# A change to a kernel

A Trainium2 kernel in raw Bass. Each change is traced through the code before it is run; then its result is given, and at the end why.

## The inputs

The reference program's inputs, by name, type and shape:

~~~text
x: float32 [16, 128, 256]
ctx_2048: float32 [16, 128, 256]
mask_Bx1xSxS_fk0: float32 [16, 1, 128, 128]
g_xattn: float32 [2]
g_ffn: float32 [2]
L0_xattn_theta_w: float32 [64, 128]
L0_xattn_theta_b: float32 [64]
L0_xattn_phi_w: float32 [64, 128]
L0_xattn_phi_b: float32 [64]
L0_xattn_g_w: float32 [64, 128]
L0_xattn_g_b: float32 [64]
L0_xattn_ln_gamma: float32 [64, 256]
L0_xattn_ln_beta: float32 [64, 256]
L0_xattn_out_w: float32 [128, 64]
L0_xattn_out_b: float32 [128]
L0_ffn_gate_w: float32 [64, 256]
L0_ffn_w_gate: float32 [64, 256, 176]
L0_ffn_w_up: float32 [64, 256, 176]
L0_ffn_w_down: float32 [64, 176, 256]
L0_ffn_sw_gate: float32 [256, 352]
L0_ffn_sw_up: float32 [256, 352]
L0_ffn_sw_down: float32 [352, 256]
L1_xattn_Wq: float32 [256, 256]
L1_xattn_Wk: float32 [256, 256]
L1_xattn_Wv: float32 [256, 256]
L1_xattn_Wo: float32 [256, 256]
L1_xattn_gate: float32 [1, 32, 1, 1]
L1_ffn_gate_weight: float32 [8, 256]
L1_ffn_w1: float32 [8, 256, 256]
L1_ffn_w2: float32 [8, 256, 256]
~~~

## The kernel

This version passes the check below. Parts that the changes do not touch are left out, as marked.

~~~python
import concourse.bass as bass
from concourse import mybir
from contextlib import ExitStack
import numpy as np
F32 = mybir.dt.float32
BF16 = mybir.dt.bfloat16
U32 = mybir.dt.uint32
I32 = mybir.dt.int32
ACT = mybir.ActivationFunctionType
ALU = mybir.AluOpType
AX = mybir.AxisListType
P = 128
B, S, H = 16, 128, 256
TOK = B * S
HC = H // P
# ... lines 16 to 23 left out
E2, CAP2 = 8, 320
SLOTS2 = E2 * CAP2
CH2 = [(0, 128), (128, 128), (256, 64)]
# ... lines 27 to 32 left out
class Count:
    def __init__(self):
        self.n = 0
    def one(self):
        self.n += 1
        return 1
    def restart(self):
        n, self.n = self.n, 0
        return n
# ... lines 42 to 47 left out
    for _ in range(3):
# ... lines 49 to 54 left out
def build(nc, x, ctx, ctxT, mask, gates, theta_w, theta_b, phi_w, phi_b, g_w, g_b, gamma, beta, out_w, out_b,
# ... lines 56 to 58 left out
    rows2 = nc.dram_tensor("rows2", [SLOTS2, H], F32, kind="Internal").ap()
    youts = nc.dram_tensor("youts", [SLOTS2 + 1, H], F32, kind="Internal").ap()
    with ExitStack() as whole:
        def sb(name, shape, dt=F32, where=whole):
            return where.enter_context(nc.sbuf_tensor(name, shape, dt))
        def sem(name):
            return whole.enter_context(nc.semaphore(name))
        pb = [whole.enter_context(nc.psum_tensor(f"bank{i}", [P, 512], F32)) for i in range(8)]
        X = sb("X", [P, B, H])
        idn = sb("idn", [P, P])
        upr = sb("upr", [P, P], BF16)
        ones_b = sb("ones_b", [P, P], BF16)
        tanh_g = sb("tanh_g", [P, 4])
# ... lines 72 to 78 left out
        slot_g = sb("slot_g", [P, B], U32)
        wt2 = sb("wt2", [P, B])
        dve_done, pool_done = sem("dve_done"), sem("pool_done")
# ... lines 82 to 89 left out
        with ExitStack() as ph:
# ... lines 91 to 126 left out
            before = sb("before", [P, W1 + 1, E1], BF16, where=ph)
# ... lines 128 to 138 left out
            with nc.Block() as block:
                @block.sync
                def _(sp):
# ... lines 142 to 177 left out
                def _(pool):
                    gp, did = nc.gpsimd, Count()
# ... lines 180 to 202 left out
                            pool.sem_inc(s["h_ready"], 1)
# ... lines 204 to 206 left out
                def _(act):
                    sc = nc.scalar
# ... lines 209 to 236 left out
                def _(dve):
# ... lines 238 to 255 left out
                    with dve.Fori(0, NIT) as it:
# ... lines 257 to 284 left out
                        for p in range(W1):
# ... lines 286 to 290 left out
                            v.scalar_tensor_tensor(st2[:, p, 1:2], st2[:, p, 0:1], st2[:, p, 0:1], st2[:, p, 1:2], ALU.mult, ALU.add).then_inc(dve_done, did.one())
                            dve.wait_ge(dve_done, did.n)
                            dve.sem_inc(s["st2_ready"], 1)
                        for p in range(W1):
# ... lines 295 to 299 left out
                            v.tensor_scalar(mvv[0:LAT, p:p + 1], mvv[0:LAT, p:p + 1], -1.0, EPS, ALU.mult, ALU.add).then_inc(dve_done, did.one())
# ... lines 301 to 306 left out
                        for p in range(W1):
                            dve.wait_ge(s["w_ready"], it * W1 + p + 1)
                            xb = X[:, bass.ds(it * W1 + p, 1), :]
                            v.scalar_tensor_tensor(xn[p][:, :], bank_b[p][:, 0:H], ob[:, 0:1], CX[:, bass.ds(it * W1 + p, 1), :].rearrange("p a h -> p (a h)"), ALU.add, ALU.add).then_inc(dve_done, did.one())
                            dve.wait_ge(dve_done, did.n)
                            v.scalar_tensor_tensor(xb.rearrange("p a h -> p (a h)"), xn[p][:, :], tanh_g[:, 0:1], xb.rearrange("p a h -> p (a h)"), ALU.mult, ALU.add).then_inc(dve_done, did.one())
# ... lines 313 to 322 left out
                        for p in range(W1):
                            dve.wait_ge(s["lg_ready"], it * W1 + p + 1)
                            v.tensor_reduce(nmax[:, p, 0:1], bank_b[p][:, 448:512], axis=AX.X, op=ALU.max, negate=True).then_inc(dve_done, did.one())
                            dve.wait_ge(dve_done, did.n)
                            dve.sem_inc(s["lnm_ready"], 1)
                        for p in range(W1):
# ... lines 329 to 342 left out
                            v.tensor_reduce(mf[:, :], eq[:, :, :].rearrange("p k e -> p e k"), axis=AX.X, op=ALU.add).then_inc(dve_done, did.one())
# ... lines 344 to 347 left out
                            v.tensor_tensor(before[:, p + 1, :], before[:, p, :], mb[:, p, :], ALU.add).then_inc(dve_done, did.one())
# ... lines 349 to 367 left out
                        for p in range(W1):
                            dve.wait_ge(s["ix_ready"], it * W1 + p + 1)
                            v.tensor_tensor(idx1f[:, :], idx1f[:, :], bank_b[p][:, 384:400], ALU.add).then_inc(dve_done, did.one())
# ... lines 371 to 373 left out
                        for p in range(W1):
                            dve.wait_ge(s["dn_ready"], it * W1 + p + 1)
                            xb = X[:, bass.ds(it * W1 + p, 1), :].rearrange("p a h -> p (a h)")
                            v.scalar_tensor_tensor(xb, bank_a[p][:, 0:H], tanh_g[:, 2:3], xb, ALU.mult, ALU.add).then_inc(dve_done, did.one())
# ... lines 378 to 380 left out
                        dve.sem_inc(dve_done, -did.restart())
# ... lines 382 to 384 left out
                    dve.sem_inc(dve_done, -did.restart())
                @block.tensor
                def _(pe):
# ... lines 388 to 390 left out
                    with pe.Fori(0, NIT) as it:
# ... lines 392 to 421 left out
                        for p in range(W1):
                            pe.wait_ge(s["h_ready"], it * W1 + p + 1)
                            t.matmul(bank_b[p][:, 0:H], ow[:, :], hh[p][:, :], start=True, stop=True).then_inc(s["w_ready"], 1)
                        for p in range(W1):
# ... lines 426 to 428 left out
                            last.then_inc(s["xt_ready"], 1)
# ... lines 430 to 459 left out
        with ExitStack() as ph:
# ... lines 461 to 469 left out
            slots_in = [sem(f"slots_in{q}") for q in range(2)]
            names = ["slots_free", "st_ready", "xsT_sb", "ug_ready", "silu_ready", "hm_ready", "ht_ready", "hT_sb", "y_ready", "y_taken"]
            s = {n: sem("e_" + n) for n in names}
            with nc.Block() as block:
                @block.sync
                def _(sp):
                    sp.dma_start(qrt[:, :], quarter).then_inc(consts_in, 16)
                    with sp.Fori(1, N2 // R2) as it:
                        for r in range(R2):
                            sp.wait_ge(experts_free, (it - 1) * R2 + r + 1)
                            sp.dma_start(wgu_sb[r][:, :, :, :], w_gu[:, bass.ds((it * R2 + r) * 4, 4), :, :]).then_inc(experts_in[r], 16)
                            sp.dma_start(wd_sb[r][:, :, :, :], w_d[:, bass.ds((it * R2 + r) * 4, 4), :, :]).then_inc(experts_in[r], 16)
                @block.gpsimd
                def _(pool):
                    gp, did = nc.gpsimd, Count()
                    for _ in range(2):
                        pool.sem_inc(s["slots_free"], 1)
                    with pool.Fori(0, N2 // R2) as it:
                        for r in range(R2):
                            q = r % 2
                            pool.wait_ge(s["slots_free"], it * R2 + r + 1)
                            gp.tensor_copy(idxc[q][:, :], idx1[:, bass.ds(it * R2 + r, 1)]).then_inc(pool_done, did.one())
                            pool.wait_ge(pool_done, did.n)
                            pool.indirect_dma_start(xs[q][:, :], None, rows1, bass.IndirectOffsetOnAxis(ap=idxc[q][:, :], axis=0),
                                                    bounds_check=TOK, oob_is_err=False).then_inc(slots_in[q], 16)
                        pool.wait_ge(pool_done, did.n)
                        pool.sem_inc(pool_done, -did.restart())
                @block.scalar
                def _(act):
                    sc = nc.scalar
                    with act.Fori(0, N2 // R2) as it:
                        for r in range(R2):
                            q, n = r % 2, it * R2 + r + 1
                            act.wait_ge(s["st_ready"], n)
                            sc.activation(xsT[q][:, :, :], pb[q][:, 0:H], ACT.Copy).then_inc(s["xsT_sb"], 1)
                            act.wait_ge(s["ug_ready"], n)
                            sc.activation(hm[q][:, :], pb[2 + q][:, 0:I1], ACT.Silu).then_inc(s["silu_ready"], 1)
                            act.wait_ge(s["ht_ready"], n)
                            sc.activation(hT[q][:, :, :], pb[4 + q][0:I1H, 0:2 * P], ACT.Copy).then_inc(s["hT_sb"], 1)
                @block.vector
                def _(dve):
                    v, did = nc.vector, Count()
                    dve.wait_ge(consts_in, 16 * 18)
                    with dve.Fori(0, N2 // R2) as it:
                        for r in range(R2):
                            q, n = r % 2, it * R2 + r + 1
                            dve.wait_ge(slots_in[q], it * 32 + (r // 2 + 1) * 16)
                            v.tensor_tensor(w4[:, q, :], xs[q][:, bass.ds(H + (it * R2 + r) * 4, 4)], qrt[:, :], ALU.mult).then_inc(dve_done, did.one())
                            dve.wait_ge(dve_done, did.n)
                            v.tensor_reduce(ws[:, q:q + 1], w4[:, q, :], axis=AX.X, op=ALU.add).then_inc(dve_done, did.one())
# ... lines 520 to 523 left out
                            v.tensor_tensor(hm[q][:, :], hm[q][:, :], pb[2 + q][:, I1:2 * I1], ALU.mult).then_inc(dve_done, did.one())
                            dve.wait_ge(dve_done, did.n)
                            dve.sem_inc(s["hm_ready"], 1)
                            dve.wait_ge(s["y_ready"], n)
                            v.tensor_scalar(yy[q][:, :], pb[6 + q][:, 0:H], ws[:, q:q + 1], None, ALU.mult).then_inc(dve_done, did.one())
                            dve.wait_ge(dve_done, did.n)
                            for k in range(3):
                                part = parts[:, bass.ds(it * R2 + r, 1), k, :].rearrange("p a h -> p (a h)")
# ... lines 532 to 538 left out
                        dve.sem_inc(dve_done, -did.restart())
                @block.tensor
                def _(pe):
                    t = nc.tensor
                    with pe.Fori(0, N2 // R2) as it:
                        for r in range(R2):
                            q, n = r % 2, it * R2 + r + 1
                            pe.wait_ge(slots_in[q], it * 32 + (r // 2 + 1) * 16)
                            for c in range(HC):
                                last = t.transpose(pb[q][:, c * P:(c + 1) * P], xs[q][:, c * P:(c + 1) * P], idn[:, :])
# ... lines 549 to 551 left out
                            for c in range(HC):
                                for e in range(4):
                                    last = t.matmul(pb[2 + q][32 * e:32 * e + 32, 0:2 * I1], xsT[q][:, c, 32 * e:32 * e + 32],
                                                    wgu_sb[r][:, e, c, :], start=c == 0, stop=c == HC - 1)
                            last.then_inc(s["ug_ready"], 1)
                            pe.wait_ge(s["hm_ready"], n)
                            for c in range(2):
                                last = t.transpose(pb[4 + q][0:I1H, c * P:(c + 1) * P], hm[q][:, c * I1H:(c + 1) * I1H], idn[:, :])
                            last.then_inc(s["ht_ready"], 1)
                            pe.wait_ge(s["hT_sb"], n)
                            for c in range(2):
                                for e in range(4):
                                    last = t.matmul(pb[6 + q][32 * e:32 * e + 32, 0:H], hT[q][:, c, 32 * e:32 * e + 32],
                                                    wd_sb[r][:, e, c, :], start=c == 0, stop=c == 1)
                            last.then_inc(s["y_ready"], 1)
# ... lines 567 to 572 stand in the diff
            g2w = sb("g2w", [P, HC, E2], where=ph)
            cosv, sinv = (sb(n, [P, HD], where=ph) for n in ("cosv", "sinv"))
            grp = sb("grp", [P, 4], where=ph)
            hg = sb("hg", [P, NH], where=ph)
            iota_t = sb("iota_t", [P, P], where=ph)
            onehot = sb("onehot", [P, N2, P], BF16, where=ph)
            cT = [sb(f"cT{p}", [P, HC, P], where=ph) for p in range(2)]
            mk = [sb(f"mk{p}", [P, P], where=ph) for p in range(2)]
            xn = sb("xc", [P, H], where=ph)
            xT = sb("xcT", [P, H + E2], where=ph)
            qk = sb("qk", [P, 2, NH, HD], where=ph)
# ... lines 584 to 605 left out
            i8 = sb("i8c", [P, 8], U32, where=ph)
            sm = sb("sm", [P, 16], where=ph)
            e8, m8, c8, pe8, n8 = (sb(n, [P, E2], where=ph) for n in ("e8", "m8", "c8", "pe8", "n8"))
            m8b = sb("m8b", [P, E2], BF16, where=ph)
            before2 = sb("before2", [P, E2], BF16, where=ph)
            sl = [sb(f"sl{p}", [P, 1], U32, where=ph) for p in range(2)]
# ... lines 612 to 618 left out
            s = {n: sem("c_" + n) for n in names}
            ctx_in = [sem(f"ctx_in{p}") for p in range(2)]
            xn4_out = [sem(f"xn4_out{p}") for p in range(2)]
            kd_in = [sem(f"kd_in{p}") for p in range(2)]
            score = pb[0:4]
            trp, otb, mb_ = pb[4], pb[5:7], pb[7]
# ... lines 625 to 630 left out
            with nc.Block() as block:
                @block.sync
                def _(sp):
# ... lines 634 to 637 left out
                    sp.dma_start(hg[:, :], hgate.rearrange("(a n) -> a n", a=1).to_broadcast([P, NH])).then_inc(consts_in, 16)
                    for p in range(2):
                        sp.sem_inc(s["cin_free"], 1)
                    def load(b, p):
                        sp.wait_ge(s["cin_free"], b + 1)
                        sp.dma_start(cT[p][:, :, :], ctxT[bass.ds(b, 1), :, :, :].rearrange("a p c t -> p (a c) t")).then_inc(ctx_in[p], 16)
                        sp.dma_start(mk[p][:, :], mask[bass.ds(b, 1), :, :].rearrange("a p k -> p (a k)")).then_inc(ctx_in[p], 16)
                    def spread_keys(b, p):
                        for a in (1, 0):
                            sp.wait_ge(s["kb_ready"], b * 2 + 2 - a)
                            for g in range(4):
# ... lines 649 to 654 stand in the diff
                        load(it * 2, 0)
                        spread_keys(it * 2 - 1, 1)
                        load(it * 2 + 1, 1)
                        spread_keys(it * 2, 0)
                    spread_keys(B - 1, 1)
                @block.gpsimd
                def _(pool):
                    gp, did = nc.gpsimd, Count()
                    gp.iota(iota_t[:, :], [[1, P]], base=0, channel_multiplier=0, allow_small_or_imprecise_dtypes=True).then_inc(pool_done, did.one())
                    for p in range(2):
                        for a in range(2):
                            gp.memset(vv[p][a][:, :, :], 0.0).then_inc(pool_done, did.one())
                    pool.wait_ge(pool_done, did.n)
                    for p in range(2):
                        for a in range(2):
                            gp.memset(vv[p][a][:, :, HD:HD + 1], 1.0).then_inc(pool_done, did.one())
# ... lines 671 to 674 left out
                    def which_slots():
                        for j in range(N2):
                            gp.tensor_scalar(onehot[:, j, :], iota_t[:, :], idx1f[:, j:j + 1], None, ALU.is_equal).then_inc(pool_done, did.one())
                        pool.wait_ge(pool_done, did.n)
                        gp.tensor_scalar(iota_t[:, :], iota_t[:, :], float(P), None, ALU.add).then_inc(pool_done, did.one())
                        pool.wait_ge(pool_done, did.n)
                        pool.sem_inc(s["one_ready"], 1)
                    def rope(b):
# ... lines 683 to 686 left out
                        gp.tensor_tensor(r4[:, :, 0:hf], q4[:, :, hf:HD], sinv[:, 0:hf].unsqueeze(1).to_broadcast([P, 2 * NH, hf]), ALU.mult).then_inc(pool_done, did.one())
                        gp.tensor_tensor(r4[:, :, hf:HD], q4[:, :, 0:hf], sinv[:, hf:HD].unsqueeze(1).to_broadcast([P, 2 * NH, hf]), ALU.mult).then_inc(pool_done, did.one())
                        pool.wait_ge(pool_done, did.n)
                        gp.tensor_tensor(q4, q4, cosv[:, :].unsqueeze(1).to_broadcast([P, 2 * NH, HD]), ALU.mult).then_inc(pool_done, did.one())
                        pool.wait_ge(pool_done, did.n)
                        gp.tensor_tensor(q4, q4, r4, ALU.add).then_inc(pool_done, did.one())
                        pool.wait_ge(pool_done, did.n)
                        pool.sem_inc(s["rope_ready"], 1)
                    def keys(b, a, spread):
# ... lines 696 to 702 left out
                        for c in range(HC):
                            gp.tensor_tensor(kb[a][:, c, :, :], kT[:, a, c, :].unsqueeze(1).to_broadcast([P, 4, P]),
# ... lines 705 to 707 left out
                    def scatter(b, p):
                        pool.wait_ge(s["sl_ready"], b + 1)
                        pool.sem_inc(pool_passed, 1)
                        pool.indirect_dma_start(rows2, bass.IndirectOffsetOnAxis(ap=sl[p][:, :], axis=0), xn4[p][:, :], None,
# ... lines 712 to 736 left out
                    pool.sem_inc(pool_done, -did.restart())
                    with pool.Fori(*LOOP) as b:
# ... lines 739 to 741 left out
                        pool.sem_inc(pool_done, -did.restart())
# ... lines 743 to 745 left out
                    pool.sem_inc(pool_done, -did.restart())
                @block.scalar
                def _(act):
                    sc = nc.scalar
                    act.wait_ge(consts_in, CONSTS3)
                    sc.activation(hg[:, :], hg[:, :], ACT.Tanh).then_inc(hgate_made, 1)
                    act.wait_ge(s["buffers_made"], 1)
                    def hook(k, b, p, has1, end1, end2):
                        if end2 and k == 2:
                            act.wait_ge(s["x4T_ready"], b - 1)
                            sc.activation(x4T[:, :, :], mb_[:, 0:H], ACT.Copy).then_inc(s["x4T_sb"], 1)
                        if end2 and k == 5:
                            act.wait_ge(s["ln_ready"], b - 1)
                            sc.activation(e8[:, :], c8[:, :], ACT.Exp, bias=sm[:, 0:1], accum_out=sm[:, 1:2]).then_inc(s["e8_ready"], 1)
# ... lines 760 to 764 left out
                        if has1 and k == 7:
                            act.wait_ge(s["qk_ready"], b + 2)
                            sc.activation(qk[:, :, :, :], mb_[:, :], ACT.Copy).then_inc(s["qk_sb"], 1)
                        if has1 and k == 8:
                            act.wait_ge(s["ka_ready"], b + 2)
                            sc.activation(ak[:, :], mb_[:, 0:H], ACT.Copy)
                            sc.activation(vv[1 - p][1][:, :, 0:HD], mb_[:, H:2 * H].rearrange("p (h d) -> p h d", d=HD), ACT.Copy).then_inc(s["ka_sb"], 1)
                        if has1 and k == 9:
                            act.wait_ge(s["v_ready"], b + 2)
                            sc.activation(vv[1 - p][0][:, :, 0:HD], mb_[:, 0:H].rearrange("p (h d) -> p h d", d=HD), ACT.Copy)
                            sc.activation(kT[:, 1, :, :], mb_[:, H:2 * H], ACT.Copy).then_inc(s["v_sb"], 1)
                        if has1 and k == 10:
                            act.wait_ge(s["qkT_ready"], b + 2)
                            sc.activation(qT[1 - p][:, :, :], mb_[:, 0:H], ACT.Copy, scale=float(HD) ** -0.5)
                            sc.activation(kT[:, 0, :, :], mb_[:, H:2 * H], ACT.Copy).then_inc(s["qkT_sb"], 1)
                        if end1 and k == 11:
                            act.wait_ge(s["aT_ready"], b)
                            sc.activation(atT[:, :, :], mb_[:, 0:H], ACT.Copy).then_inc(s["aT_sb"], 1)
                    def evacuate(b, w):
                        if w < NM:
                            act.wait_ge(s["tr_ready"], b * U + w + 1)
                            sc.activation(prT[w % 2][:, :, :], trp[:, :], ACT.Copy).then_inc(s["evac_main"], 1)
                    def outputs(b, w):
                        act.wait_ge(s["ot_ready"], b * 4 + w // 4 + 1)
                        sc.activation(ots[w // 4 % 2][:, :, :], otb[w // 4 % 2][:, :], ACT.Copy).then_inc(s["ot_sb"], 1)
# ... lines 790 to 820 left out
                def _(dve):
# ... lines 822 to 833 left out
                    def normalise(i, a, done, count, dst, src):
# ... lines 835 to 840 left out
                        if i == 2:
                            v.tensor_scalar(w, mv[:, a, 1:2], EPS, None, ALU.add).then_inc(done, count.one())
                        if i == 3:
                            v.tensor_scalar(t.bitcast(I32), w.bitcast(I32), 1, None, ALU.arith_shift_right).then_inc(done, count.one())
                        if i == 4:
                            v.tensor_scalar(y.bitcast(I32), t.bitcast(I32), -1.0, float(RSQRT_MAGIC), ALU.mult, ALU.add).then_inc(done, count.one())
# ... lines 847 to 850 left out
                        if i in (7, 10, 13):
                            v.scalar_tensor_tensor(y, half, 1.5, y, ALU.add, ALU.mult).then_inc(done, count.one())
                        if i == 14:
                            v.tensor_scalar(dst, src, mv[:, a, 0:1], y, ALU.subtract, ALU.mult).then_inc(done, count.one())
                    def combined(b, slot):
                        if slot == 4:
                            dve.wait_ge(s["comb_ready"], b + 1)
                            v.scalar_tensor_tensor(batch(b), mb_[:, 0:H], tanh_g[:, 2:3], batch(b), ALU.mult, ALU.add).then_inc(s["norm_done"], norm.one())
# ... lines 859 to 870 left out
                    def attended(b, slot):
# ... lines 872 to 881 left out
                        if slot == 25:
                            dve.wait_ge(s["att_done"], att.n)
                            v.tensor_tensor(at[:, :, :], at[:, :, :], at2[:, :, :], ALU.add).then_inc(s["att_done"], att.one())
                            dve.wait_ge(s["att_done"], att.n)
                            dve.sem_inc(s["at_ready"], 1)
                    def projected(b, slot):
                        if slot == 40:
                            dve.wait_ge(s["wo_ready"], b + 1)
                            v.scalar_tensor_tensor(batch(b), mb_[:, 0:H], tanh_g[:, 1:2], batch(b), ALU.mult, ALU.add).then_inc(s["end_done"], end.one())
# ... lines 891 to 894 left out
                    def routed(b, p, slot):
# ... lines 896 to 903 left out
                        if slot == 12:
                            dve.wait_ge(s["lg_ready"], b + 1)
                            v.tensor_copy(c8[:, :], mb_[:, 0:E2]).then_inc(s["end_done"], end.one())
# ... lines 907 to 916 left out
                        if slot == 16:
                            dve.wait_ge(s["end_done"], end.n)
                            v.tensor_scalar(m8[:, :], iota_e[:, 0:E2], sm[:, 2:3], None, ALU.is_equal).then_inc(s["end_done"], end.one())
# ... lines 920 to 928 left out
                        if slot == 21:
                            dve.wait_ge(s["xcT_sb"], b + 4)
                            v.tensor_tensor(n8[:, :], xT[:, H:H + E2], m8[:, :], ALU.mult).then_inc(s["end_done"], end.one())
                            v.tensor_tensor(before2[:, :], before2[:, :], m8b[:, :], ALU.add).then_inc(s["end_done"], end.one())
                        if slot == 23:
                            dve.wait_ge(s["end_done"], end.n)
                            v.tensor_reduce(sm[:, 4:5], pe8[:, :], axis=AX.X, op=ALU.add).then_inc(s["end_done"], end.one())
                            v.tensor_reduce(sm[:, 5:6], n8[:, :], axis=AX.X, op=ALU.add).then_inc(s["end_done"], end.one())
                        if slot == 24:
                            dve.wait_ge(s["end_done"], end.n)
                            v.tensor_scalar(sm[:, 6:7], sm[:, 5:6], float(CAP2), None, ALU.is_le).then_inc(s["end_done"], end.one())
                            v.scalar_tensor_tensor(sm[:, 8:9], sm[:, 2:3], float(CAP2), sm[:, 5:6], ALU.mult, ALU.add).then_inc(s["end_done"], end.one())
                        if slot == 26:
                            dve.wait_ge(s["end_done"], end.n)
                            v.tensor_tensor(wt2[:, bass.ds(b, 1)], sm[:, 4:5], sm[:, 6:7], ALU.mult).then_inc(s["end_done"], end.one())
                            v.tensor_scalar(sm[:, 7:8], sm[:, 6:7], -SKIP, SKIP - 1.0, ALU.mult, ALU.add).then_inc(s["end_done"], end.one())
                        if slot == 27:
                            dve.wait_ge(s["end_done"], end.n)
                            v.tensor_tensor(sm[:, 8:9], sm[:, 8:9], sm[:, 7:8], ALU.add).then_inc(s["end_done"], end.one())
                        if slot == 28:
                            dve.wait_ge(s["end_done"], end.n)
                            v.tensor_copy(sl[p][:, :], sm[:, 8:9]).then_inc(s["end_done"], end.one())
                            v.tensor_scalar(slot_g[:, bass.ds(b, 1)], sm[:, 8:9], float(SLOTS2), None, ALU.min).then_inc(s["end_done"], end.one())
# ... lines 952 to 967 left out
                    def outputs(b, w):
                        a, half = w // 8, w // 4 % 2
                        dve.wait_ge(s["ob_ready"], b * 4 + w // 4 + 1)
                        v.tensor_copy(oa[:, a, 16 * half:16 * half + 16, :], otb[w // 4 % 2][:, :].rearrange("p (h d) -> p h d", d=32)[:, :, 0:HD + 1]).then_inc(s["o_taken"], 1)
                    def turn(b, p, loads, has1, end1, end2, first=False):
                        dve.wait_ge(dve_done, did.n)
                        for u in range(U):
                            dve.wait_ge(s["sc_ready"], b * U + u + 1)
                            sp4 = score[u % 4][:, :].rearrange("p (h t) -> p h t", h=4)
                            if u < NM:
                                v.tensor_tensor(sp4, sp4, mk[p][:, :].unsqueeze(1).to_broadcast([P, 4, P]), ALU.add).then_inc(dve_done, did.one())
# ... lines 979 to 982 left out
                            v.tensor_reduce(nm[:, u % 4, :], sp4, axis=AX.X, op=ALU.max, negate=True).then_inc(s["nm_ready"], 1)
# ... lines 984 to 998 left out
                    def restart():
                        for done, count in ((dve_done, did), (s["norm_done"], norm), (s["end_done"], end), (s["att_done"], att)):
                            dve.wait_ge(done, count.n)
                            dve.sem_inc(done, -count.restart())
# ... lines 1003 to 1022 left out
                def _(pe):
# ... lines 1024 to 1107 left out
                    def transposes(b, w, first=False):
                        pe.wait_ge(s["p_ready"], b * U + w + 1)
                        if w == 0 and not first:
                            pe.wait_ge(s["evac_ad"], b * NM)
                        if 1 <= w <= NM:
                            pe.wait_ge(s["evac_main"], b * NM + w)
                        if w > NM:
                            pe.wait_ge(s["evac_ad"], b * NM + w - NM)
                        for h in range(4):
                            last = t.transpose(trp[:, h * P:(h + 1) * P], pr[w % 4][:, h, :], idn[:, :])
                        last.then_inc(s["tr_ready"], 1)
# ... lines 1119 to 1130 left out
                    def outputs(b, w):
                        pe.wait_ge(s["ot_sb"], b * 4 + w // 4 + 1)
                        for k in range(4):
                            last = t.transpose(otb[w // 4 % 2][:, k * P:(k + 1) * P], ots[w // 4 % 2][:, k, :], idn[:, :])
                        last.then_inc(s["ob_ready"], 1)
                    def turn(b, p, loads, spread, has1, has2, end1, end2, first=False):
                        pe.wait_ge(kd_in[p], spread)
                        for u in range(U):
# ... lines 1139 to 1151 left out
                            if u in (0, 4) and not first:
                                outputs(b - 1, 8 + u)
                            if u in (8, 12):
                                outputs(b, u - 8)
# ... lines 1156 to 1163 left out
                    with pe.Fori(*LOOP) as b:
                        turn(b, 0, b * 16 + 32, b * 64 + 128, True, True, True, True)
                        turn(b + 1, 1, b * 16 + 64, b * 64 + 128, True, True, True, True)
                    for b, has1, has2, end1, end2 in LASTS:
                        turn(b, b % 2, 32 * ((b + 1) // 2 + 1), 128 * (b // 2 + 1), has1, has2, end1, end2)
                    for w in (14, 15):
                        transposes(B - 1, w)
                        values(B - 1, 1, w - 1)
                    values(B - 1, 1, 15)
                    outputs(B - 1, 8)
                    outputs(B - 1, 12)
# ... lines 1175 to 1209 stand in the diff
                    for q in range(2):
                        act.sem_inc(y_out[q], 32)
                    with act.Fori(0, E2 // 2) as it:
                        for q in range(2):
# ... lines 1214 to 1242 stand in the diff
                        pool.wait_ge(pool_done, did.n)
                        pool.sem_inc(pool_done, -did.restart())
# ... lines 1245 to 1301 stand in the diff
    from concourse.bass_utils import run_bass_kernel_spmd
    import ml_dtypes
    g = {k: np.asarray(v) for k, v in a.items()}
    f = np.float32
    inv = 1.0 / 10000.0 ** (np.arange(0, HD, 2, dtype=f) / HD)
    emb = np.outer(np.arange(S, dtype=f), inv)
    emb = np.concatenate([emb, emb], -1)
    cosv, sinv = np.cos(emb).astype(f), np.sin(emb).astype(f)
    sinv[:, :HD // 2] *= -1
    rows = np.arange(P)
    wgu = np.concatenate([g["L0_ffn_w_gate"], g["L0_ffn_w_up"]], -1)
    ins = {
        "x": g["x"].transpose(1, 0, 2), "ctx": g["ctx_2048"].transpose(1, 0, 2),
        "ctxT": g["ctx_2048"].transpose(0, 2, 1).reshape(B, HC, P, S).transpose(0, 2, 1, 3),
# ... lines 1316 to 1330 left out
        "gate2_w": g["L1_ffn_gate_weight"].T.reshape(HC, P, E2).transpose(1, 0, 2),
        "w1": g["L1_ffn_w1"].reshape(E2, HC, P, H).transpose(2, 0, 1, 3),
        "w2": g["L1_ffn_w2"].reshape(E2, HC, P, H).transpose(2, 0, 1, 3),
        "ident": np.eye(P, dtype=f), "upper": np.triu(np.ones((P, P), f)).astype(ml_dtypes.bfloat16),
        "cos": cosv, "sin": sinv,
        "group": (rows[:, None] % 32 // 8 == np.arange(4)).astype(f),
        "quarter": (rows[:, None] // 32 == np.arange(4)).astype(f),
# ... lines 1338 to 1343 left out
    args.append(nc.dram_tensor("out_x", (P, B, H), _mb.dt.float32, kind="ExternalOutput").ap())
# ... lines 1345 to 1347 left out
~~~

## The check

Each version is built for the chip and then run in the instruction-level simulator with its race detector on. The run must end, and the outputs must be finite and agree with the reference within bounds. A version can fail by a data race, a semaphore race, a deadlock, NaN or inf, wrong values, a read of memory that it has not written, or a refusal by the build. The simulator fills memory that was never written with NaN and refuses most reads of bytes that still belong to an earlier tile.

## Change 1, to the kernel above

~~~diff
--- before.py
+++ after.py
@@ -567,6 +567,10 @@
                             pe.wait_ge(s["y_taken"], n)
                             pe.sem_inc(experts_free, 1)
         phase12.close()
+        phase34 = ExitStack()
+        w1s = [sb(f"w1s{q}", [P, HC, H], where=phase34) for q in range(2)]
+        w2s = [sb(f"w2s{q}", [P, HC, H], where=phase34) for q in range(2)]
+        w1_in, w2_in = [sem(f"w1_in{q}") for q in range(2)], [sem(f"w2_in{q}") for q in range(2)]
         with ExitStack() as ph:
             wq = sb("wq", [P, HC, 3 * H], where=ph)
             wo_sb = sb("wo_sb", [P, HC, H], where=ph)
@@ -649,6 +653,9 @@
                                 sp.dma_start(kd[p][a][32 * g:32 * g + 32, :, 4 * g:4 * g + 4, :], kb[a][32 * g:32 * g + 32, :, :, :]).then_inc(kd_in[p], 16)
                     load(0, 0)
                     load(1, 1)
+                    for q in range(2):
+                        sp.dma_start(w1s[q][:, :, :], w1[:, q, :, :]).then_inc(w1_in[q], 16)
+                        sp.dma_start(w2s[q][:, :, :], w2[:, q, :, :]).then_inc(w2_in[q], 16)
                     sp.wait_ge(s["kd_zero"], 4)
                     spread_keys(0, 0)
                     with sp.Fori(1, B // 2) as it:
@@ -1175,35 +1182,38 @@
                     for b, has1, has2, end1, end2 in ENDS:
                         for k in range(U):
                             hook(k, b, b % 2, 0, has1, has2, end1, end2)
+        NY = 8
         with ExitStack() as ph:
-            w1s = [sb(f"w1s{q}", [P, HC, H], where=ph) for q in range(2)]
-            w2s = [sb(f"w2s{q}", [P, HC, H], where=ph) for q in range(2)]
             xe = [sb(f"xe{q}", [P, 3, H], where=ph) for q in range(2)]
             xeT = [sb(f"xeT{q}", [P, HC, CAP2], where=ph) for q in range(2)]
             mid = [sb(f"mid{q}", [P, HC, CAP2], where=ph) for q in range(2)]
             ye = [sb(f"ye{q}", [P, 3, H], where=ph) for q in range(2)]
-            sgc = [sb(f"sgc{q}", [P, 1], U32, where=ph) for q in range(2)]
-            yg = [sb(f"yg{q}", [P, H], where=ph) for q in range(2)]
-            res = [sb(f"res{q}", [P, H], where=ph) for q in range(2)]
-            names = ["in_free", "xt_ready", "xt_sb", "h_ready", "h_sb", "y_ready", "y_sb", "yg_free", "res_ready"]
+            sgc = [sb(f"sgc{q}", [P, 1], U32, where=ph) for q in range(NY)]
+            yg = [sb(f"yg{q}", [P, H], where=ph) for q in range(NY)]
+            wt2g = sb("wt2g", [P, B], where=ph)
+            names = ["xt_ready", "xt_sb", "h_ready", "h_sb", "y_ready", "y_sb", "yg_free", "res_ready"]
             s = {n: sem("d_" + n) for n in names}
-            e_in = [sem(f"e_in{q}") for q in range(2)]
+            rows_in = [sem(f"rows_in{q}") for q in range(2)]
             y_out = [sem(f"y_out{q}") for q in range(2)]
-            yg_in = [sem(f"yg_in{q}") for q in range(2)]
-            res_out = [sem(f"res_out{q}") for q in range(2)]
+            yg_in = [sem(f"yg_in{q}") for q in range(NY)]
+            res_out = sem("res_out")
             with nc.Block() as block:
                 @block.sync
                 def _(sp):
+                    def load_rows(e, q):
+                        sp.dma_start(xe[q][:, 0:2, :], rows2[bass.ds(e * CAP2, 2 * P), :].rearrange("(c p) n -> p c n", p=P)).then_inc(rows_in[q], 16)
+                        sp.dma_start(xe[q][0:64, 2, :], rows2[bass.ds(e * CAP2 + 2 * P, 64), :]).then_inc(rows_in[q], 16)
                     for q in range(2):
-                        sp.sem_inc(s["in_free"], 1)
-                    with sp.Fori(0, E2 // 2) as it:
+                        load_rows(q, q)
+                    with sp.Fori(0, E2 // 2 - 1) as it:
                         for q in range(2):
-                            e = it * 2 + q
-                            sp.wait_ge(s["in_free"], e + 1)
-                            sp.dma_start(w1s[q][:, :, :], w1[:, bass.ds(e, 1), :, :].rearrange("p a c n -> p (a c) n")).then_inc(e_in[q], 16)
-                            sp.dma_start(w2s[q][:, :, :], w2[:, bass.ds(e, 1), :, :].rearrange("p a c n -> p (a c) n")).then_inc(e_in[q], 16)
-                            sp.dma_start(xe[q][:, 0:2, :], rows2[bass.ds(e * CAP2, 2 * P), :].rearrange("(c p) n -> p c n", p=P)).then_inc(e_in[q], 16)
-                            sp.dma_start(xe[q][0:64, 2, :], rows2[bass.ds(e * CAP2 + 2 * P, 64), :]).then_inc(e_in[q], 16)
+                            e = it * 2 + q + 2
+                            sp.wait_ge(s["xt_ready"], it * 2 + q + 1)
+                            load_rows(e, q)
+                            sp.wait_ge(s["h_ready"], it * 2 + q + 1)
+                            sp.dma_start(w1s[q][:, :, :], w1[:, bass.ds(e, 1), :, :].rearrange("p a c n -> p (a c) n")).then_inc(w1_in[q], 16)
+                            sp.wait_ge(s["y_ready"], it * 2 + q + 1)
+                            sp.dma_start(w2s[q][:, :, :], w2[:, bass.ds(e, 1), :, :].rearrange("p a c n -> p (a c) n")).then_inc(w2_in[q], 16)
                 @block.scalar
                 def _(act):
                     sc = nc.scalar
@@ -1214,29 +1224,24 @@
                             n = it * 2 + q + 1
                             act.wait_ge(s["h_ready"], n)
                             for m in range(HC):
-                                last = sc.activation(mid[q][:, m, :], pb[2 + m][:, 0:CAP2], ACT.Gelu)
+                                last = sc.activation(mid[q][:, m, :], pb[2 + 2 * q + m][:, 0:CAP2], ACT.Gelu)
                             last.then_inc(s["h_sb"], 1)
-                            act.wait_ge(s["y_sb"], n)
+                            act.wait_ge(s["y_sb"], n + 1)
                             act.dma_start(youts[bass.ds((it * 2 + q) * CAP2, 2 * P), :].rearrange("(c p) n -> p c n", p=P), ye[q][:, 0:2, :]).then_inc(y_out[q], 16)
                             act.dma_start(youts[bass.ds((it * 2 + q) * CAP2 + 2 * P, 64), :], ye[q][0:64, 2, :]).then_inc(y_out[q], 16)
-                    for q in range(2):
-                        act.sem_inc(res_out[q], 16)
                     with act.Fori(0, B // 2) as it:
-                        for q in range(2):
-                            act.wait_ge(s["res_ready"], it * 2 + q + 1)
-                            act.dma_start(out[:, bass.ds(it * 2 + q, 1), :].rearrange("p a h -> p (a h)"), res[q][:, :]).then_inc(res_out[q], 16)
-                    for q in range(2):
-                        act.wait_ge(res_out[q], 16 * (B // 2 + 1))
+                        act.wait_ge(s["res_ready"], it * 2 + 2)
+                        act.dma_start(out[:, bass.ds(it * 2, 2), :], X[:, bass.ds(it * 2, 2), :]).then_inc(res_out, 16)
+                    act.wait_ge(res_out, 16 * (B // 2))
                 @block.gpsimd
                 def _(pool):
                     gp, did = nc.gpsimd, Count()
                     for q in range(2):
-                        pool.sem_inc(s["yg_free"], 1)
                         pool.wait_ge(y_out[q], 32 * (E2 // 2 + 1))
-                    with pool.Fori(0, B // 2) as it:
-                        for q in range(2):
-                            pool.wait_ge(s["yg_free"], it * 2 + q + 1)
-                            gp.tensor_copy(sgc[q][:, :], slot_g[:, bass.ds(it * 2 + q, 1)]).then_inc(pool_done, did.one())
+                    with pool.Fori(0, B // NY) as it:
+                        for q in range(NY):
+                            pool.wait_ge(s["yg_free"], it * NY + q + 1)
+                            gp.tensor_copy(sgc[q][:, :], slot_g[:, bass.ds(it * NY + q, 1)]).then_inc(pool_done, did.one())
                             pool.wait_ge(pool_done, did.n)
                             pool.indirect_dma_start(yg[q][:, :], None, youts, bass.IndirectOffsetOnAxis(ap=sgc[q][:, :], axis=0),
                                                     bounds_check=SLOTS2, oob_is_err=False).then_inc(yg_in[q], 16)
@@ -1245,57 +1250,75 @@
                 @block.vector
                 def _(dve):
                     v, did = nc.vector, Count()
-                    with dve.Fori(0, E2 // 2) as it:
+                    dve.sem_inc(s["y_sb"], 1)
+                    for _ in range(NY):
+                        dve.sem_inc(s["yg_free"], 1)
+                    v.tensor_scalar(wt2g[:, :], wt2[:, :], tanh_g[:, 3:4], None, ALU.mult).then_inc(dve_done, did.one())
+                    def transposed(n, q):
+                        dve.wait_ge(s["xt_ready"], n)
+                        for c in range(HC):
+                            last = v.tensor_copy(xeT[q][:, c, :], pb[c][:, 0:CAP2])
+                        last.then_inc(s["xt_sb"], 1)
+                    def outputs(n, q, stored):
+                        dve.wait_ge(s["y_ready"], n)
+                        dve.wait_ge(y_out[q], stored)
+                        v.tensor_copy(ye[q][:, 0:2, :], pb[6][:, :])
+                        v.tensor_copy(ye[q][0:64, 2, :], pb[7][0:64, 0:H]).then_inc(s["y_sb"], 1)
+                    for q in range(2):
+                        transposed(q + 1, q)
+                    with dve.Fori(0, E2 // 2 - 1) as it:
                         for q in range(2):
-                            n = it * 2 + q + 1
-                            dve.wait_ge(s["xt_ready"], n)
-                            for c in range(HC):
-                                v.tensor_copy(xeT[q][:, c, :], pb[c][:, 0:CAP2]).then_inc(dve_done, did.one())
-                            dve.wait_ge(dve_done, did.n)
-                            dve.sem_inc(s["xt_sb"], 1)
-                            dve.wait_ge(s["y_ready"], n)
-                            dve.wait_ge(y_out[q], it * 32 + 32)
-                            v.tensor_copy(ye[q][:, 0:2, :], pb[4][:, :]).then_inc(dve_done, did.one())
-                            v.tensor_copy(ye[q][0:64, 2, :], pb[5][0:64, 0:H]).then_inc(dve_done, did.one())
-                            dve.wait_ge(dve_done, did.n)
-                            dve.sem_inc(s["y_sb"], 1)
-                        dve.wait_ge(dve_done, did.n)
-                        dve.sem_inc(dve_done, -did.restart())
-                    with dve.Fori(0, B // 2) as it:
-                        for q in range(2):
+                            transposed(it * 2 + q + 3, q)
+                            outputs(it * 2 + q + 1, q, it * 32 + 32)
+                    for q in range(2):
+                        outputs(E2 - 1 + q, q, 16 * E2)
+                    dve.wait_ge(dve_done, did.n)
+                    dve.sem_inc(dve_done, -did.restart())
+                    with dve.Fori(0, B // NY) as it:
+                        for q in range(NY):
                             dve.wait_ge(yg_in[q], it * 16 + 16)
-                            v.tensor_scalar(yg[q][:, :], yg[q][:, :], wt2[:, bass.ds(it * 2 + q, 1)], tanh_g[:, 3:4], ALU.mult, ALU.mult).then_inc(dve_done, did.one())
-                            dve.wait_ge(dve_done, did.n)
-                            dve.wait_ge(res_out[q], it * 16 + 16)
-                            v.tensor_tensor(res[q][:, :], yg[q][:, :], X[:, bass.ds(it * 2 + q, 1), :].rearrange("p a h -> p (a h)"), ALU.add).then_inc(dve_done, did.one())
-                            dve.wait_ge(dve_done, did.n)
-                            dve.sem_inc(s["res_ready"], 1)
+                            xb = X[:, bass.ds(it * NY + q, 1), :].rearrange("p a h -> p (a h)")
+                            v.scalar_tensor_tensor(xb, yg[q][:, :], wt2g[:, bass.ds(it * NY + q, 1)], xb, ALU.mult, ALU.add).then_inc(s["res_ready"], 1)
+                            dve.wait_ge(s["res_ready"], it * NY + q + 1)
                             dve.sem_inc(s["yg_free"], 1)
-                        dve.wait_ge(dve_done, did.n)
-                        dve.sem_inc(dve_done, -did.restart())
                 @block.tensor
                 def _(pe):
                     t = nc.tensor
-                    with pe.Fori(0, E2 // 2) as it:
+                    def transposes(q, rows):
+                        pe.wait_ge(rows_in[q], rows)
+                        for c in range(HC):
+                            for o, m in CH2:
+                                last = t.transpose(pb[c][:, o:o + m], xe[q][0:m, o // P, c * P:(c + 1) * P], idn[0:m, 0:m])
+                        last.then_inc(s["xt_ready"], 1)
+                    def hidden(n, q, weights):
+                        pe.wait_ge(w1_in[q], weights)
+                        pe.wait_ge(s["xt_sb"], n)
+                        for m in range(HC):
+                            for c in range(HC):
+                                last = t.matmul(pb[2 + 2 * q + m][:, 0:CAP2], w1s[q][:, c, m * P:(m + 1) * P], xeT[q][:, c, :], start=c == 0, stop=c == HC - 1)
+                        last.then_inc(s["h_ready"], 1)
+                    def outputs(n, q, weights):
+                        pe.wait_ge(w2_in[q], weights)
+                        pe.wait_ge(s["y_sb"], n)
+                        pe.wait_ge(s["h_sb"], n)
+                        for j, (o, m) in enumerate(CH2):
+                            for c in range(HC):
+                                last = t.matmul(pb[6 + j // 2][0:m, (j % 2) * H:(j % 2) * H + H], mid[q][:, c, o:o + m], w2s[q][:, c, :], start=c == 0, stop=c == HC - 1)
+                        last.then_inc(s["y_ready"], 1)
+                    transposes(0, 32)
+                    pe.wait_ge(s["xt_sb"], 1)
+                    transposes(1, 32)
+                    hidden(1, 0, 16)
+                    with pe.Fori(0, E2 // 2 - 1) as it:
                         for q in range(2):
-                            n = it * 2 + q + 1
-                            pe.wait_ge(e_in[q], it * 64 + 64)
-                            for c in range(HC):
-                                for o, m in CH2:
-                                    last = t.transpose(pb[c][:, o:o + m], xe[q][0:m, o // P, c * P:(c + 1) * P], idn[0:m, 0:m])
-                            last.then_inc(s["xt_ready"], 1)
-                            pe.wait_ge(s["xt_sb"], n)
-                            for m in range(HC):
-                                for c in range(HC):
-                                    last = t.matmul(pb[2 + m][:, 0:CAP2], w1s[q][:, c, m * P:(m + 1) * P], xeT[q][:, c, :], start=c == 0, stop=c == HC - 1)
-                            last.then_inc(s["h_ready"], 1)
-                            pe.wait_ge(s["h_sb"], n)
-                            for j, (o, m) in enumerate(CH2):
-                                for c in range(HC):
-                                    last = t.matmul(pb[4 + j // 2][0:m, (j % 2) * H:(j % 2) * H + H], mid[q][:, c, o:o + m], w2s[q][:, c, :], start=c == 0, stop=c == HC - 1)
-                            last.then_inc(s["y_ready"], 1)
-                            pe.wait_ge(s["y_sb"], n)
-                            pe.sem_inc(s["in_free"], 1)
+                            pe.wait_ge(s["xt_sb"], it * 2 + q + 2)
+                            transposes(q, it * 32 + 64)
+                            hidden(it * 2 + q + 2, 1 - q, it * 16 + 16 + 16 * q)
+                            outputs(it * 2 + q + 1, q, it * 16 + 16)
+                    hidden(E2, 1, 8 * E2)
+                    for q in range(2):
+                        outputs(E2 - 1 + q, q, 8 * E2)
+        phase34.close()
 def kernel(**a):
     import concourse.bacc as bacc
     from concourse import mybir as _mb
~~~

### Trace

1. Hunks in order.
 - Hunk 1 opens `phase34` after `phase12.close()`: `w1s`, `w2s` (four tiles of 2 KiB per partition, 8 KiB) and semaphores `w1_in`, `w2_in`.
 - Hunk 2: in the attention phase, sync loads experts 0 and 1 into those tiles.
 - Hunk 3 rewrites the allocations (`NY = 8`, eight `sgc`/`yg`/`yg_in`, `wt2g`, `rows_in`, one `res_out`; `res`, `e_in`, `in_free` go) and the sync loop.
 - Hunk 4: Gelu reads banks `2 + 2 * q + m`, stores wait `y_sb` at n + 1, output goes from `X` in pairs, and pool gathers through eight slots.
 - Hunk 5 software-pipelines vector and tensor, with `y` moved to banks 6 and 7, and closes `phase34`.

2. Lifetimes. `phase34` is entered before the attention `ph` and closed after the last `ph`, so the nesting is last-in first-out. The attention phase carries 8 KiB more. Its total cannot be formed because its allocations are partly left out. The last phase loses 2 KiB of `res`, gains 6 KiB of `yg` and small columns, and is light. Semaphores: the last phase had 9 + 8 = 17 names; it now has 8 + 2 + 2 + 8 + 1 = 21, plus four for weights. The Trainium skill gives 256 per core; the printed names come nowhere near that, though the full count is left out.

3. Prefetch. `sp.dma_start(w1s[q][:, :, :], w1[:, q, :, :])` has shape [128, 2, 256] on both sides, since `w1` is laid out partition, expert, chunk, column. Nothing in the attention phase touches these tiles. The first reader is `hidden(1, 0, 16)`, behind `pe.wait_ge(w1_in[q], weights)`. `outputs(1, 0, 16)` does the same for `w2_in[0]`. One DMA gives 16, so the full count means the data has landed.

4. Weight counts. After the prefetch and three reloads each `w1_in[q]` reaches 64. `hidden(it*2+q+2, 1-q, it*16+16+16*q)`: it=0, q=0 is expert 1, buffer 1, count 16. At q=1 it is expert 2, buffer 0, count 32. At it=1 the calls are expert 3 at 32 and expert 4 at 48; at it=2, q=1, expert 6 in buffer 0 at 64. The tail `hidden(E2, 1, 8 * E2)` is expert 7 at 64. Outputs use 16, 32, 48 by `it`, and 64 in the tail. All match the loads.

5. Could a reload overwrite weights in use? Sync waits `h_ready` at it*2+q+1, the completion of the last matmul reading that expert's `w1s[q]`, and `y_ready` likewise for `w2s[q]`. The Trainium skill says matmuls complete in program order, so the last one covers the earlier ones. Each later DMA on a weight semaphore is issued only after the tensor engine has passed the former count, so no partial counts mix.

6. Rows. `load_rows(q, q)` gives 32 per slot through two DMAs, and `transposes(0, 32)` asks for both. Reloading waits `xt_ready` at it*2+q+1, after the transposes read `xe[q]`. Loop counts are 64, 96, 128, against 32 + 3*32 = 128. Partitions 64 to 127 of chunk 2 are never loaded, but the transpose reads `xe[q][0:m, o // P, ...]` with m = 64 there.

7. Does the reordering deadlock? Tensor order: T1, T2, H1, then (T3, H2, O1), (T4, H3, O2), up to (T8, H7, O6), H8, O7, O8. Vector order: X1, X2, (X3, Y1), (X4, Y2), up to (X8, Y6), Y7, Y8.
 - T3 needs rows 2, which sync loads after `xt_ready` 1.
 - O1 needs `y_sb` 1 (the seed) and Gelu 1, which needs only H1.
 - Sync then passes `h_ready` 1 and `y_ready` 1, and loads rows 3 for T4.
 - Y1 raises `y_sb` to 2, ACT stores expert 0 and runs Gelu 2, and O2 proceeds.
 - Middle trip it=1, q=0: T5 asks for `xt_sb` 4 (X4 precedes Y2) and rows 4, which sync loads after `y_ready` 2 from O2.
 - Last: T8 asks for `xt_sb` 7; O8 asks for `y_sb` 8, from Y7, and `h_sb` 8.
 No cycle appears.

8. PSUM. Banks 0 and 1: T(n+1) waits `xt_sb` n, so the vector copies are complete. Banks 2 to 5: H3 reuses banks 2 and 3 after O1 waited `h_sb` 1; H8 reuses 4 and 5 after O6 waited `h_sb` 6. Banks 6 and 7: O(n) waits `y_sb` n, reached by Y(n-1). In bank 6, group j=1 starts after group j=0 has finished accumulating, so clearing its bits costs nothing. Each output is at most 320 columns, within one bank.

9. SBUF reuse. X3 writes `xeT[0]` after `xt_ready` 3; T3 follows H1 on the tensor engine, so H1's reads are done. X4 against H2 holds likewise. `mid[q]` for Gelu n: the preceding ACT wait is `y_sb` at n, so Y(n-1) and hence O(n-2) are complete. `ye[q]`: `y_out` has 32 + 32*it before reuse, and `16 * E2` = 128 is 32 + 3*32 for the tail.

10. Is one increment on the second of two vector copies enough? In `outputs`, the first copy to `ye[q][:, 0:2, :]` has no increment. The Trainium skill makes VectorE a strict FIFO whose next operation starts only when the pipe has emptied in the ordinary case. Its stale-read warning concerns a consumer without a semaphore; here the consumers wait for the later copy's completion. The two copies do not depend on each other, so the step closes.

11. Seeds. `y_sb` and `yg_free` are raised only by vector, the seed first. ACT seeds `y_out[q]` with 32 before its DMAs, and the first wait at 32 can be met only by that seed, since a store depends on the copy after it. Pool's final 160 is 32 + 4*32, so all of the expert rows of `youts` have landed before the gather.

12. Gather. Trip 0 takes batches 0 to 7, with `yg_free` 1 to 8 from the seeds; trip 1 asks for 9 to 16, each after vector has consumed that slot. This also proves the old DMA finished with `sgc[q]`. `yg_in[q]` counts 16 and 32. Pool's restart after the loop body resets the eight increments.

13. Combine. `wt2g` is written through `dve_done`, and `dve.wait_ge(dve_done, did.n)` precedes its first use. The operation `scalar_tensor_tensor(xb, yg, wt2g column, xb, mult, add)` has SBUF operands all starting at partition 0, output equal to one input exactly, and forms X + y * (wt2 * tanh), the former product regrouped. No `dve_done` increments remain in the loop.

14. Output. ACT waits `res_ready` at 2, 4, up to 16, then sends two batches of `X`; these are final by then. `res_out` reaches 8*16 = 128, the awaited total, and only the total is awaited, so mixed arrivals do no harm. Vector does not write those batches again.

15. Weighing. No fault was met in any printed place. The riskiest new access is the reload of `w1s[q]` beside matmuls of the other buffer, closed by `sp.wait_ge(s["h_ready"], it * 2 + q + 1)`. The remaining doubt is the unprinted attention-phase space and the uncounted semaphores. The forecast is a pass.

Verdict before the run: it passes the check (chance of passing: 88 in 100).

### Result

The version passed the check.

## Why change 1 passed

A near version failed with a data race:

~~~text
RaceCondition: Single-core race (core 0)
WRITE(res0) without proper synchronization with prior op READ(res0) that updates res_out to 16, but this WRITE only waited on res_out >= 0. The prior op is SDMA packets on HWDGE queue of Activation (qActDynamicHW) engines 0,1,2,3,4,5,6,7,8,9,10,11,12,13,14,15 (#16 on engine 0).
[cut]
~~~

From that version to this one:

~~~diff
--- before.py
+++ after.py
@@ -1191,5 +1191,4 @@
             sgc = [sb(f"sgc{q}", [P, 1], U32, where=ph) for q in range(NY)]
             yg = [sb(f"yg{q}", [P, H], where=ph) for q in range(NY)]
-            res = [sb(f"res{q}", [P, H], where=ph) for q in range(NY)]
             wt2g = sb("wt2g", [P, B], where=ph)
             names = ["xt_ready", "xt_sb", "h_ready", "h_sb", "y_ready", "y_sb", "yg_free", "res_ready"]
@@ -1231,9 +1230,8 @@
                             act.dma_start(youts[bass.ds((it * 2 + q) * CAP2, 2 * P), :].rearrange("(c p) n -> p c n", p=P), ye[q][:, 0:2, :]).then_inc(y_out[q], 16)
                             act.dma_start(youts[bass.ds((it * 2 + q) * CAP2 + 2 * P, 64), :], ye[q][0:64, 2, :]).then_inc(y_out[q], 16)
-                    with act.Fori(0, B // NY) as it:
-                        for q in range(NY):
-                            act.wait_ge(s["res_ready"], it * NY + q + 1)
-                            act.dma_start(out[:, bass.ds(it * NY + q, 1), :].rearrange("p a h -> p (a h)"), res[q][:, :]).then_inc(res_out, 16)
-                    act.wait_ge(res_out, 16 * B)
+                    with act.Fori(0, B // 2) as it:
+                        act.wait_ge(s["res_ready"], it * 2 + 2)
+                        act.dma_start(out[:, bass.ds(it * 2, 2), :], X[:, bass.ds(it * 2, 2), :]).then_inc(res_out, 16)
+                    act.wait_ge(res_out, 16 * (B // 2))
                 @block.gpsimd
                 def _(pool):
@@ -1281,5 +1279,5 @@
                             dve.wait_ge(yg_in[q], it * 16 + 16)
                             xb = X[:, bass.ds(it * NY + q, 1), :].rearrange("p a h -> p (a h)")
-                            v.scalar_tensor_tensor(res[q][:, :], yg[q][:, :], wt2g[:, bass.ds(it * NY + q, 1)], xb, ALU.mult, ALU.add).then_inc(s["res_ready"], 1)
+                            v.scalar_tensor_tensor(xb, yg[q][:, :], wt2g[:, bass.ds(it * NY + q, 1)], xb, ALU.mult, ALU.add).then_inc(s["res_ready"], 1)
                             dve.wait_ge(s["res_ready"], it * NY + q + 1)
                             dve.sem_inc(s["yg_free"], 1)
~~~

The easiest place to break was the output. Change 1 takes away the vector's `dve.wait_ge(res_out[q], it * 16 + 16)`, so nothing on the vector engine waits for a DMA into `out` any more. That is sound only if no source of those DMAs is written again.

Here it holds. The result goes into `xb`, the slice `X[:, bass.ds(it * NY + q, 1), :]`. Over two trips of eight slots, it * NY + q takes 0 to 15 once each. ACT sends pair `it` only after `act.wait_ge(s["res_ready"], it * 2 + 2)`, when both batches are written, and `act.wait_ge(res_out, 16 * (B // 2))` holds the end until all eight DMAs are done.

The near version kept `res[q]` with eight slots for sixteen batches. On trip 1, batch 8 writes `res[0]`, which the DMA of batch 0 may still be reading. `yg_free` and `res_ready` are raised by the vector engine alone, so neither shows that an output DMA has finished reading. The message names this: WRITE(res0) after READ(res0) "that updates res_out to 16", with a wait of "res_out >= 0". The allocation, the ACT loop and the vector's destination are the lines that differ.

The deciding rule, that a compute engine's rewrite must wait for the reading DMA's completion, comes from the message. The Trainium skill agrees: a DMA's semaphore at its full count is what shows it finished. Chip behaviour: not run.

The trace in hindsight. Step 14 decided it: "Vector does not write those batches again" is the property the near version lacked, since its slots `res0` to `res7` were each written twice. Recounted: `res_ready` waits run 2 to 16, and `res_out` reaches 8 * 16 = 128. Step 15 ranked the reload of `w1s[q]` as riskiest; the near run shows the output source was the place that broke. Step 2 left the attention-phase space and the full semaphore count open because lines are left out; the pass settles that the build accepts both. Step 10 inferred that the second copy's completion covers the first; the simulator accepted it, which proves nothing for the chip.

To carry over. When a change removes a wait on an output DMA's semaphore, count how often each source slot of that DMA is written: slots reused on a later trip need the wait, or another signal that shows that the DMA has finished reading, while slices not written again after their DMA is sent, as in `X` here, do not.
